# A change to a kernel

A Trainium2 kernel in raw Bass. Each change is traced through the code before it is run; then its result is given, and at the end why.

## The inputs

From the reference program:

~~~python
kernel_name = 'mk_seq_postln_d1_jaxref_r8_5db406'
~~~

The reference program's inputs, by name, type and shape:

~~~text
L0_attn_hidden_states: float32 [1, 2048, 128]
L0_attn_Wq: float32 [128, 256]
L0_attn_Wk: float32 [128, 256]
L0_attn_Wv: float32 [128, 1024]
L0_attn_Wo: float32 [1024, 128]
L0_ffn_P_w: float32 [64, 128]
L0_ffn_U1: float32 [12, 64]
L0_ffn_U2: float32 [12, 64]
L0_ffn_U3: float32 [12, 64]
L0_ffn_W1: float32 [12, 128, 128]
L0_ffn_W2: float32 [12, 128, 128]
L0_ffn_b2: float32 [12, 128]
~~~

## The kernel

This version passes the check below. Parts that the changes do not touch are left out, as marked.

~~~python
from contextlib import ExitStack
import numpy as np
import concourse.bass as bass
from concourse import mybir
F32 = mybir.dt.float32
BF16 = mybir.dt.bfloat16
F32R = mybir.dt.float32r
ALU = mybir.AluOpType
ACT = mybir.ActivationFunctionType
AX_X = mybir.AxisListType.X
T, D = 2048, 128
NH, DK, DV = 16, 16, 64
P = 128
NCH = T // P
BODY = 4
NIT = NCH // BODY
PAIR = 2 * P
GRP = 512
NA = DK + 1
NF = NA * (NA + 1) // 2
NX = NF - P
KFW = P + 32
DE = DV + 1
VW = DE + 1
HALVES = (slice(0, P // 2), slice(P // 2, P))
HPG = 4
NG = NH // HPG
HPB = 7
EPS_Z, EPS_LN = 1e-12, 1e-5
NPIECE = 6
Q_PARTS = (0, 1, 0, 2, 0, 1)
K_PARTS = (0, 0, 1, 0, 2, 1)
KS = NPIECE * DK
NE, NR, TOPK = 12, 3, 3
EU = 4
NU = NE // EU
ZW = NE + 5
SENT = 3.0e38
def shape_constants():
# ... lines 40 to 48 left out
    stacked = np.zeros((KS, NF), np.float32)
    for part in range(3):
        r = Q_PARTS.index(part) * DK
        stacked[r:r + DK] = form
    c = np.zeros((P, 2 * P + P + 32 + 4), np.float32)
# ... lines 54 to 62 left out
    sentinels = np.tile(-SENT / 2.0 ** np.arange(5, dtype=np.float32), (P, NR, 1)).astype(np.float32)
    return c, sentinels
def count(it, k, per, extra):
    return it * (BODY * per) + (k * per + extra)
def row(tile, it, k):
    if isinstance(it, int):
        return tile[:, it * BODY + k]
    return tile[:, bass.ds(it * BODY + k, 1)].squeeze(1)
def columns(tile, it, k):
    if isinstance(it, int):
        return tile[:, (it * BODY + k) * P:(it * BODY + k + 1) * P]
    return tile[:, bass.ds(it * (BODY * P) + k * P, P)]
def block_kernel(nc, x, xT, wqk, wkv, wo, p_w, uT, w1T, w2T, b2, consts, sents, out):
    parts_dram = nc.dram_tensor("qk_parts", [3, 2, NH * DK, T], BF16, kind="Internal").ap()
    with ExitStack() as ctx:
        def sb(name, shape, dt=F32):
            return ctx.enter_context(nc.sbuf_tensor(name, shape, dt))
        def sem(name):
            return ctx.enter_context(nc.semaphore(name))
        bank = [ctx.enter_context(nc.psum_tensor(f"bank{b}", [P, 512], F32)) for b in range(8)]
        state_bank, prep_bank, out_bank = bank[0:3], bank[3:6], bank[6:8]
        x_all = sb("x_all", [P, NCH, D])
        xT_all = sb("xT_all", [D, T])
        wqk_sb = sb("wqk_sb", [D, 2 * NH * DK])
        w_raw = sb("w_raw", [D, NE * D])
        wkv_sb = w_raw[:, 0:NH * DV + NH * DK]
        wkv_hi, wkv_lo = (sb(f"wkv_{n}", [D, NH * DV + NH * DK], F32R) for n in ("hi", "lo"))
        wo_sb = sb("wo_sb", [P, NH * DV // P, D])
        cst = sb("cst", [P, 3 * P + 36])
# ... lines 92 to 113 left out
        qx = sb("qx", [P, NG, P])
        sq = sb("sq", [P, NH, P])
        at = sb("at", [P, NH, P])
        v1 = sb("v1", [P, NH, VW])
        k2 = sb("k2", [P, NH, 2 * NA])
        ksum = sb("ksum", [P, NH])
        kdiag = sb("kdiag", [P, NH, NA])
        kf = sb("kf", [P, NH, KFW])
        st = sb("st", [P, NH, VW])
        sx = sb("sx", [P, NG, HPG, DE])
        den = sb("den", [P, NH])
        rden = sb("rden", [P, NH])
        yn = sb("yn", [P, NH, DV])
        yT = sb("yT", [P, NH * DV // P, P])
        res = sb("res", [P, D])
        stats = sb("stats", [P, 6])
        mv = sb("mv", [P, 2])
        table_probe = sb("table_probe", [P, 1])
        sd = sb("sd", [P, 1])
        rs = sb("rs", [P, 1])
        x1c = sb("x1c", [P, D])
        x1T = sb("x1T", [D, P])
        zc = sb("zc", [P, NR, ZW])
        top = sb("top", [P, NR, 8])
        zm = sb("zm", [P, NR, ZW])
        with ExitStack() as room:
            def part_tile(name, dt=BF16):
                return room.enter_context(nc.sbuf_tensor(name, [P, 4, GRP], dt))
            hi = [part_tile(f"hi{b}") for b in range(2)]
            mid = [part_tile(f"mid{b}") for b in range(2)]
            low = [part_tile(f"low{b}") for b in range(2)]
            rem = part_tile("rem", F32)
        w1_hi, w1_lo, w2_hi, w2_lo = (sb(n, [D, NE * D], F32R) for n in ("w1_hi", "w1_lo", "w2_hi", "w2_lo"))
        xb = [sb(f"xb{b}", [D, P]) for b in range(BODY)]
        xb_hi, xb_lo = ([sb(f"xb_{n}{b}", [D, P], F32R) for b in range(2)] for n in ("hi", "lo"))
        acc1, acc2 = sb("acc1", [P, 2, D]), sb("acc2", [P, 2, D])
        ostats = sb("ostats", [P, 6])
        half1, half2 = sb("half1", [P, 2, D]), sb("half2", [P, 2, D])
        hsum = [sb(f"hsum{b}", [P, D]) for b in range(2)]
        pair1, pair2 = sb("pair1", [P, D]), sb("pair2", [P, D])
        with ExitStack() as room:
            q_st, k_st = ([room.enter_context(nc.sbuf_tensor(f"{n}_st{b}", [KS, NH, PAIR], BF16)) for b in range(2)]
                          for n in "qk")
        prod1, prod2 = sb("prod1", [P, EU, D]), sb("prod2", [P, EU, D])
        rest1, rest2 = sb("rest1", [P, D]), sb("rest2", [P, D])
        hh = [sb(f"hh{b}", [P, D]) for b in range(2)]
        c3b2 = sb("c3b2", [P, D])
        hT = sb("hT", [P, P])
        hT_hi, hT_lo = sb("hT_hi", [P, P], F32R), sb("hT_lo", [P, P], F32R)
        cT = sb("cT", [P, P])
        omv_c = sb("omv_c", [P, 2])
        omv, osd, ors = sb("omv", [P, NCH, 2]), sb("osd", [P, NCH]), sb("ors", [P, NCH])
        in_qk, in_xT, in_kv, in_cst, in_routers, in_x, in_wo, in_w1, in_w2, in_b2 = (
            sem(f"loaded_{n}") for n in ("wqk_and_first_x", "xT", "wkv", "consts", "routers", "x", "wo", "w1", "w2", "b2"))
        proj_done, hi_ready, rem_ready = sem("proj_done"), sem("hi_ready"), sem("rem_ready")
        mid_ready_a, mid_ready_v = sem("mid_ready_scalar"), sem("mid_ready_vector")
        low_ready, low_ready_g = sem("low_ready"), sem("low_ready_gpsimd")
        stored = [[sem(f"parts_stored{b}_{n}") for n in "qk"] for b in range(2)]
        stacked = [sem(f"stacked{b}") for b in range(2)]
        init_v, init_g = sem("init_vector"), sem("init_gpsimd")
        qf_done, qx_done, s_done, kv_done = sem("qf_done"), sem("qx_done"), sem("s_done"), sem("kv_done")
# ... lines 175 to 184 left out
        x1t_saved, wkv_ready = sem("x1t_saved"), sem("wkv_parts_ready")
        N_INIT_V, N_INIT_G = 4, 7
        SPLIT = (slice(0, NCH - BODY), slice(NCH - BODY, NCH))
        STORED = 3 * 16
        mix_step, sh_ready, ex_ready, mix_ready = (sem(n) for n in ("mix_step", "sh_ready", "ex_ready", "mix_ready"))
        cw_ready, l1_done, l2_done, turned, took = (sem(n) for n in ("cw_ready", "l1_done", "l2_done", "turned", "took"))
        xb_loaded = [sem(f"xb_loaded{b}") for b in range(BODY)]
        b2_ready = sem("b2_ready")
        xhi_ready, xlo_ready = sem("x1T_hi_ready"), sem("x1T_lo_ready")
        w_hi_ready, w_lo_ready, hlo_ready = sem("w_hi_ready"), sem("w_lo_ready"), sem("hidden_lo_ready")
        b2_done, mixed1, mixed2, prod1_ready, prod2_ready = (sem(n) for n in ("b2_done", "mixed1", "mixed2", "prod1_ready", "prod2_ready"))
        hsum_ready, h_ready, half1_ready, half2_ready = (sem(n) for n in ("hsum_ready", "h_ready", "half1_ready", "half2_ready"))
        sum_step, rest2_ready, pair2_ready = (sem(n) for n in ("sum_step", "rest2_ready", "pair2_ready"))
        ysum_ready, ovar_ready, osd_ready, ors_ready, oc_ready, ostep = (sem(n) for n in ("ysum_ready", "ovar_ready", "osd_ready", "ors_ready", "oc_ready", "ostep"))
        out_saved = sem("out_saved")
        DVE_E = 2 * EU
        with nc.Block() as block:
            @block.sync
            def _(sp):
                sp.dma_start(wqk_sb[:], wqk).then_inc(in_qk, 16)
                sp.dma_start(xT_all[:, 0:GRP], xT[:, 0:GRP]).then_inc(in_qk, 16)
                sp.dma_start(xT_all[:, GRP:T], xT[:, GRP:T]).then_inc(in_xT, 16)
                sp.dma_start(cst[:], consts).then_inc(in_cst, 16)
                sp.dma_start(wkv_sb, wkv).then_inc(in_kv, 16)
                sp.dma_start(pw_sb[:], p_w).then_inc(in_routers, 16)
                sp.dma_start(uT_sb[:], uT).then_inc(in_routers, 16)
                sp.dma_start(sent_sb[:], sents).then_inc(in_routers, 16)
                def store_parts(g):
                    for which in range(2):
                        sp.wait_ge(low_ready, g + 2)
                        sp.wait_ge(low_ready_g, 3 * g + (4, 6)[which])
                        for part, tile in enumerate((hi, mid, low)):
                            dst = parts_dram[part, which, :, g * GRP:(g + 1) * GRP].rearrange("(t p) n -> p t n", p=P)
                            sp.dma_start(dst, tile[g % 2][:, 2 * which:2 * which + 2, :]).then_inc(stored[g % 2][which], 16)
                def load_pair(b, p):
                    for which, (dst, parts) in enumerate(((q_st[b], Q_PARTS), (k_st[b], K_PARTS))):
                        for j, part in enumerate(parts):
                            src = parts_dram[part, which, :, bass.ds(p * PAIR, PAIR)]
                            sp.dma_start(dst[j * DK:(j + 1) * DK, :, :],
                                         src.rearrange("(h i) n -> i h n", i=DK)).then_inc(stacked[b], 16)
                store_parts(0)
                store_parts(1)
                for which in range(2):
                    sp.wait_ge(stored[0][which], STORED * 2)
                load_pair(0, 0)
                load_pair(1, 1)
                store_parts(2)
                store_parts(3)
                sp.dma_start(x_all[:], x.rearrange("(c p) d -> p c d", p=P)).then_inc(in_x, 16)
                sp.dma_start(wo_sb[:], wo.rearrange("(t p) d -> p t d", p=P)).then_inc(in_wo, 16)
                for b in range(2):
                    for which in range(2):
                        sp.wait_ge(stored[b][which], STORED * 3)
                sp.wait_ge(wkv_ready, 2)
                sp.dma_start(w_raw[:], w1T).then_inc(in_w1, 16)
                with sp.Fori(0, NIT - 1) as it:
                    for b in range(2):
                        sp.wait_ge(s_done, count(it, 2 * b + 2, NG, 0))
                        load_pair(b, it * 2 + (2 + b))
                def stage(it, k):
                    sp.dma_start(xb[k % BODY][:], columns(x1T_all, it, k)).then_inc(xb_loaded[k % BODY], 16)
                sp.wait_ge(w_lo_ready, 1)
                sp.dma_start(w_raw[:], w2T).then_inc(in_w2, 16)
                sp.wait_ge(x1t_saved, BODY + 1)
                for k in range(BODY):
                    stage(0, k)
                sp.wait_ge(x1t_saved, NCH + 1)
                with sp.Fori(0, NIT - 1) as it:
                    for k in range(BODY):
                        sp.wait_ge(xlo_ready, count(it, k, 1, 1))
                        stage(it, k + BODY)
                for g in range(NIT):
                    sp.wait_ge(oc_ready, BODY * (g + 1))
                    sp.dma_start(out[g * BODY * P:(g + 1) * BODY * P, :].rearrange("(c p) d -> p c d", p=P),
                                 x1_all[:, g * BODY:(g + 1) * BODY, :]).then_inc(out_saved, 16)
                sp.wait_ge(out_saved, 16 * NIT)
            @block.tensor
            def _(pe):
                pe.wait_ge(in_qk, 32)
                with pe.Fori(0, T // GRP // 2) as gg:
                    for b in range(2):
                        if b == 1:
                            pe.wait_ge(in_xT, 16)
                        for t in range(4):
                            pe.wait_ge(rem_ready, gg * 8 + (4 * b + t + 1))
                            nc.tensor.matmul(bank[4 * b + t][:], wqk_sb[:, t * P:(t + 1) * P],
                                             xT_all[:, bass.ds(gg * (2 * GRP) + b * GRP, GRP)],
                                             start=True, stop=True).then_inc(proj_done, 1)
                pe.wait_ge(init_g, N_INIT_G)
                pe.wait_ge(rem_ready, 4 * (T // GRP) + 4)
                for b in range(3):
                    nc.tensor.matmul(state_bank[b][:], zeros[:, 0:P], zeros[:], start=True, stop=True)
                pe.wait_ge(rem_ready, 4 * (T // GRP) + 6)
                pe.wait_ge(init_v, 1)
                def query_features(it, k, g):
                    b, off = (k // 2) % 2, (k % 2) * P
                    nc.tensor.matmul(prep_bank[g % 3][:], form_bf[0:KS, 0:P],
                                     q_st[b][:, HPG * g:HPG * g + HPG, off:off + P],
                                     start=True, stop=True).then_inc(qf_done, 1)
                def query_rest(it, k):
                    b, off = (k // 2) % 2, (k % 2) * P
                    for j in range(HPG):
                        mm = nc.tensor.matmul(prep_bank[1][32 * j:32 * j + 32, :], form_bf[0:KS, P:P + 32],
                                              q_st[b][:, j:NH:HPG, off:off + P], start=True, stop=True)
                    mm.then_inc(qx_done, 1)
                def scores(it, k, g):
                    b, off = (k // 2) % 2, (k % 2) * P
                    for j in range(HPG):
                        h = HPG * g + j
                        mm = nc.tensor.matmul(prep_bank[(5 + g) % 3][:, j * P:(j + 1) * P],
                                              k_st[b][:, h, off:off + P], q_st[b][:, h, off:off + P],
                                              start=True, stop=True)
                    mm.then_inc(s_done, 1)
                def keys_values(it, k, u):
                    n = 512 if u < 2 else NH * DK
                    for i, (xp, wp) in enumerate(((x_hi, wkv_hi), (x_hi, wkv_lo), (x_lo, wkv_hi))):
                        mm = nc.tensor.matmul(prep_bank[u][:, 0:n], xp[:], wp[:, u * 512:u * 512 + n],
                                              start=(i == 0), stop=(i == 2))
                    mm.then_inc(kv_done, 1)
# ... lines 304 to 315 left out
                def prep_rest(it, k):
                    pe.wait_ge(qf_ready, count(it, k, NG, 2))
                    query_rest(it, k)
                def prep_scores(it, k, g):
                    if g < 2:
                        pe.wait_ge(qf_ready, count(it, k, NG, 3 + g))
                    elif g == 2:
                        pe.wait_ge(qx_ready, count(it, k, 1, 1))
                    else:
                        pe.wait_ge(sq_ready, count(it, k, NG, 1))
                    scores(it, k, g)
                def prep_kv(it, k, u):
                    pe.wait_ge(sq_ready, count(it, k, NG, 2 + u))
                    if u == 0:
                        pe.wait_ge(xc_ready, count(it, k, 2, 2))
                    keys_values(it, k, u)
# ... lines 332 to 369 left out
                def grow_rest(it, k):
                    for h in range(NH):
                        g, j = h // HPG, h % HPG
                        o = state_bank[2][32 * j:32 * j + 32, (2 + g) * DE:(2 + g) * DE + VW]
                        mm = nc.tensor.matmul(o, kf[:, h, P:KFW], v1[:, h, :], start=False, stop=True,
                                              skip_group_check=True)
                    mm.then_inc(st_done, 1)
                def turn_y(it, k, u):
                    ob = out_bank[(9 * k + 4 + u) % 2]
                    pe.wait_ge(yn_ready, count(it, k, NG, 4 if u else 3))
                    for j in range(4):
                        y2 = yn[:].rearrange("p h e -> p (h e)")
                        mm = nc.tensor.transpose(ob[:, j * P:(j + 1) * P], y2[:, (4 * u + j) * P:(4 * u + j + 1) * P], ident)
                    mm.then_inc(yt_done, 1)
                def project_y(it, k):
                    ob = out_bank[(9 * k + 6) % 2]
                    if k == 0:
                        pe.wait_ge(in_wo, 16)
                    pe.wait_ge(yt_ready, count(it, k, 2, 2))
                    for j in range(8):
                        mm = nc.tensor.matmul(ob[:, 0:D], yT[:, j, :], wo_sb[:, j, :], start=(j == 0), stop=(j == 7))
                    mm.then_inc(wo_done, 1)
                def turn_x1(it, k):
                    ob = out_bank[(9 * k + 7) % 2]
                    pe.wait_ge(x1_ready, count(it, k, 1, 1))
                    nc.tensor.transpose(ob[:, 0:P], x1c[:], ident).then_inc(x1t_done, 1)
                def route(it, k):
                    ob = out_bank[(9 * k + 8) % 2]
                    pe.wait_ge(x1t_ready, count(it, k, 1, 2))
                    nc.tensor.matmul(ob[:, 0:P], x1T[:], route_w[:], start=True, stop=True).then_inc(z_done, 1)
# ... lines 400 to 427 left out
                for u in (0, 2, 1):
                    prep_kv(0, 0, u)
                pe.wait_ge(rem_ready, 4 * (T // GRP) + 8)
                pe.wait_ge(in_routers, 16 * 3)
                nc.tensor.matmul(out_bank[0][:, 0:NR * NE], pw_sb[:], uT_sb[:], start=True, stop=True).then_inc(rw_done, 1)
# ... lines 433 to 435 left out
                for k in range(BODY - 1):
                    chunk(NIT - 1, k)
                def in_parts(dst, hi, lo, w_hi, w_lo, u):
                    cols = slice(u * EU * D, (u + 1) * EU * D)
                    nc.tensor.matmul(dst[:], hi[:], w_hi[:, cols], start=True, stop=False)
                    nc.tensor.matmul(dst[:], hi[:], w_lo[:, cols], start=False, stop=False)
                    return nc.tensor.matmul(dst[:], lo[:], w_hi[:, cols], start=False, stop=True)
                def first(it, k, units):
                    pe.wait_ge(xhi_ready, count(it, k, 1, 1))
                    pe.wait_ge(xlo_ready, count(it, k, 1, 1))
                    for u in units:
                        if u == 2:
                            pe.wait_ge(prod1_ready, count(it, k, 1, 1))
                        else:
                            pe.wait_ge(mixed1, count(it, k, DVE_E, EU * (u + 1)))
                        in_parts(bank[u], xb_hi[k % 2], xb_lo[k % 2], w1_hi, w1_lo, u).then_inc(l1_done, 1)
                def turn(it, k):
                    pe.wait_ge(took, count(it, k, 3, 3))
                    pe.wait_ge(h_ready, count(it, k, 1, 1))
                    pe.wait_ge(cw_ready, count(it, k, 1, 1))
                    nc.tensor.transpose(bank[6][:, 0:P], hh[k % 2][:], ident)
                    nc.tensor.transpose(bank[6][:, P:2 * P], cw[k % BODY][:], ident).then_inc(turned, 1)
                def second(it, k):
                    pe.wait_ge(took, count(it, k, 3, 6))
                    pe.wait_ge(prod2_ready, count(it, k, 1, 1))
                    pe.wait_ge(mixed2, count(it, k, DVE_E, 2))
                    pe.wait_ge(hlo_ready, count(it, k, 1, 1))
                    nc.tensor.matmul(bank[7][:, 0:D], cT[:], b2_sb[:], start=True, stop=True).then_inc(b2_done, 1)
                    for u in (2, 0, 1):
                        if u < 2:
                            pe.wait_ge(mixed2, count(it, k, DVE_E, EU * (u + 1)))
                        in_parts(bank[3 + u], hT_hi, hT_lo, w2_hi, w2_lo, u).then_inc(l2_done, 1)
                def step_behind(it, k, left):
                    if left >= 2:
# ... lines 470 to 485 left out
                turn_x1(*last)
                first(0, 1, (2, 0))
                route(*last)
                first(0, 1, (1,))
                pe.wait_ge(in_b2, 16)
                pe.wait_ge(z_ready, NCH + 1)
                turn(0, 0)
                second(0, 0)
                with pe.Fori(0, NIT - 1) as it:
                    for k in range(BODY):
                        step_behind(it, k, BODY)
                for k in range(BODY):
                    step_behind(NIT - 1, k, BODY - 1 - k)
            @block.scalar
            def _(act):
                def part(t, dst, src, ready):
                    nc.scalar.activation(dst[:, t, :], src, ACT.Copy).then_inc(ready, 1)
                act.sem_inc(st_ready, 1)
                act.sem_inc(v_ready, 2)
                act.sem_inc(x1t_ready, 1)
                for b in range(2):
                    for which in range(2):
                        act.sem_inc(stored[b][which], STORED)
                def high(g, t):
                    act.wait_ge(proj_done, 4 * g + t + 1)
                    act.wait_ge(stored[g % 2][t // 2], (g // 2 + 1) * STORED)
                    part(t, hi[g % 2], bank[4 * (g % 2) + t][:], hi_ready)
                def middle(g, t):
                    act.wait_ge(rem_ready, 8 + 4 * g + t + 1)
                    part(t, mid[g % 2], rem[:, t, :], mid_ready_a)
                for g in range(T // GRP):
                    high(g, 0)
                    if g:
                        middle(g - 1, 3)
                    high(g, 1)
                    high(g, 2)
                    middle(g, 1)
                    high(g, 3)
                middle(T // GRP - 1, 3)
                act.wait_ge(in_cst, 16)
                def load_table(function):
                    nc.scalar.activation(table_probe[:], one_col, function)
                def query_squares(it, k, g):
                    act.wait_ge(qf_done, count(it, k, NG, g + 1))
                    nc.scalar.activation(qf[:, HPG * g:HPG * g + HPG, :], prep_bank[g % 3][:].rearrange("p (h n) -> p h n", h=HPG),
                                         ACT.Square, bias=main_bias).then_inc(qf_ready, 1)
                def rest_squares(it, k):
                    act.wait_ge(qx_done, count(it, k, 1, 1))
                    nc.scalar.activation(qx[:], prep_bank[1][:].rearrange("p (g n) -> p g n", g=NG),
                                         ACT.Square, bias=rest_bias).then_inc(qx_ready, 1)
                def score_squares(it, k, g, first=False):
                    act.wait_ge(s_done, count(it, k, NG, g + 1))
                    if not first:
                        act.wait_ge(at_ready, count(it, k, NG, g - 3))
                    nc.scalar.activation(sq[:, HPG * g:HPG * g + HPG, :], prep_bank[(5 + g) % 3][:].rearrange("p (h n) -> p h n", h=HPG),
                                         ACT.Square, bias=one_col, scale=0.25).then_inc(sq_ready, 1)
                def take_values(it, k, u):
                    act.wait_ge(kv_done, count(it, k, 3, 2 * u + 1))
                    nc.scalar.activation(v1[:, 8 * u:8 * u + 8, 0:DV], prep_bank[u][:].rearrange("p (h e) -> p h e", e=DV),
                                         ACT.Copy).then_inc(v_ready, 1)
                def take_state(it, k, b):
                    act.wait_ge(st_done, count(it, k, 3, b + 1))
                    n = min(HPB, NH - HPB * b)
                    nc.scalar.activation(st[:, HPB * b:HPB * b + n, 0:DE],
# ... lines 550 to 557 left out
                def take_turned_y(it, k, u):
                    act.wait_ge(yt_done, count(it, k, 2, u + 1))
                    nc.scalar.activation(yT[:, 4 * u:4 * u + 4, :],
                                         out_bank[(9 * k + 4 + u) % 2][:].rearrange("p (j n) -> p j n", j=4),
                                         ACT.Copy).then_inc(yt_ready, 1)
                def deviation(it, k):
                    act.wait_ge(var_ready, count(it, k, 1, 1))
                    nc.scalar.activation(sd[:], mv[:, 1:2], ACT.Sqrt, bias=eps_col).then_inc(sd_ready, 1)
                def take_turned_x1(it, k):
                    act.wait_ge(x1t_done, count(it, k, 1, 1))
                    act.wait_ge(x1t_saved, count(it, k, 1, 1))
                    nc.scalar.activation(x1T[:], out_bank[(9 * k + 7) % 2][:, 0:P], ACT.Copy).then_inc(x1t_ready, 1)
                def routing_exp(half):
                    act.wait_ge(sh_ready, half + 1)
                    e = ex[:, SPLIT[half]].rearrange("p c r e -> p (c r e)")
                    nc.scalar.activation(e, e, ACT.Exp).then_inc(ex_ready, 1)
                def expert_weights_high(dst, loaded, piece):
                    if piece == 0:
                        act.wait_ge(loaded, 16)
                    cols = slice(piece * EU * D, (piece + 1) * EU * D)
                    cast = nc.scalar.activation(dst[:, cols], w_raw[:, cols], ACT.Copy)
                    if piece == NU - 1:
                        cast.then_inc(w_hi_ready, 1)
                def chunk(it, k, routing=False, weights=None):
                    n = k + 1
                    query_squares(it, n, 0)
                    if routing:
                        routing_exp(0)
                    for g in range(1, NG):
                        if weights:
                            expert_weights_high(*weights, g - 1)
                        query_squares(it, n, g)
                    take_state(it, k, 0)
                    rest_squares(it, n)
                    score_squares(it, n, 0)
                    take_turned_y(it, k, 0)
                    take_turned_y(it, k, 1)
                    score_squares(it, n, 1)
                    take_state(it, k, 1)
                    score_squares(it, n, 2)
                    score_squares(it, n, 3)
                    deviation(it, k)
                    take_state(it, k, 2)
                    take_turned_x1(it, k)
                    take_values(it, n, 0)
                    take_values(it, n, 1)
                for g in range(NG):
                    query_squares(0, 0, g)
                rest_squares(0, 0)
                for g in range(NG):
                    score_squares(0, 0, g, first=True)
                take_values(0, 0, 0)
                take_values(0, 0, 1)
                with act.Fori(0, NIT - 1) as it:
                    load_table(ACT.Sqrt)
                    for k in range(BODY):
                        chunk(it, k)
                load_table(ACT.Sqrt)
                for k in range(BODY - 1):
                    chunk(NIT - 1, k, routing=(k == 1), weights=((w1_hi, in_w1), None, (w2_hi, in_w2))[k])
                act.sem_inc(took, 3)
                act.sem_inc(prod1_ready, 1)
                act.sem_inc(prod2_ready, 1)
                def weigh(it, k, r, b, dst):
                    for j in range(EU):
                        e = (r * NE) + 2 * EU + j
                        last = nc.scalar.activation(dst[:, j, :], bank[b][:, j * D:(j + 1) * D], ACT.Copy,
                                                    scale=cw[k % BODY][:, e:e + 1])
                    return last
                def hidden_products(it, k):
                    act.wait_ge(cw_ready, count(it, k, 1, 1))
                    act.wait_ge(l1_done, count(it, k, NU, 1))
                    act.wait_ge(half1_ready, count(it, k, 1, 1))
                    weigh(it, k, 0, 2, prod1).then_inc(prod1_ready, 1)
                def output_products(it, k):
                    act.wait_ge(b2_done, count(it, k, 1, 1))
                    nc.scalar.activation(c3b2[:], bank[7][:, 0:D], ACT.Copy).then_inc(b2_ready, 1)
                    act.wait_ge(l2_done, count(it, k, NU, 1))
                    act.wait_ge(rest2_ready, count(it, k, 1, 1))
                    weigh(it, k, 1, 5, prod2).then_inc(prod2_ready, 1)
                def gelu(it, k):
                    act.wait_ge(hsum_ready, count(it, k, 1, 1))
                    nc.scalar.activation(hh[k % 2][:], hsum[k % 2][:], ACT.Gelu).then_inc(h_ready, 1)
                def take(it, k):
                    act.wait_ge(turned, count(it, k, 1, 1))
                    nc.scalar.activation(hT_hi[:], bank[6][:, 0:P], ACT.Copy).then_inc(took, 1)
                    nc.scalar.activation(hT[:], bank[6][:, 0:P], ACT.Copy).then_inc(took, 1)
                    nc.scalar.activation(cT[:], bank[6][:, P:2 * P], ACT.Copy).then_inc(took, 1)
                def deviations(half):
                    c = SPLIT[half]
                    act.wait_ge(ovar_ready, c.stop)
                    nc.scalar.activation(osd[:, c], omv[:, c, 1], ACT.Sqrt, bias=eps_col).then_inc(osd_ready, 1)
                def x1_high(it, k, earlier=True):
                    act.wait_ge(xb_loaded[k % BODY], (it + (k // BODY + 1)) * 16)
                    if earlier:
                        act.wait_ge(l1_done, count(it, k, NU, -NU))
                    nc.scalar.activation(xb_hi[k % 2][:], xb[k % BODY][:], ACT.Copy).then_inc(xhi_ready, 1)
# ... lines 655 to 659 left out
                    if left >= 2:
                        hidden_products(it, k + 2)
                    if left >= 3:
                        x1_high(it, k + 3)
                x1_high(0, 0, earlier=False)
                x1_high(0, 1, earlier=False)
                last = (NIT - 1, BODY - 1)
                take_turned_y(*last, 0)
                take_turned_y(*last, 1)
                deviation(*last)
                hidden_products(0, 0)
                take_turned_x1(*last)
                hidden_products(0, 1)
                x1_high(0, 2)
                gelu(0, 0)
                take(0, 0)
                routing_exp(1)
                with act.Fori(0, NIT - 1) as it:
                    load_table(ACT.Gelu)
                    for k in range(BODY):
                        expert_chunk(it, k, BODY)
                for k in range(BODY):
                    expert_chunk(NIT - 1, k, BODY - 1 - k)
                    if k == 1:
                        deviations(0)
                deviations(1)
            @block.vector
            def _(dve):
                dve.sem_inc(rem_ready, 8)
                dve.sem_inc(low_ready, 1)
                dve.sem_inc(k2_ready, 1)
                dve.sem_inc(z_ready, 1)
                dve.wait_ge(in_cst, 16)
                nc.vector.tensor_copy(form_bf[:], cst[:, 2 * P:3 * P + 32]).then_inc(init_v, 1)
                nc.vector.memset(route_w[:], 0.0).then_inc(init_v, 1)
                nc.vector.memset(k2[:, :, DK:2 * NA:NA], 1.0).then_inc(init_v, 1)
                with dve.Fori(0, T // GRP // 2) as gg:
                    def remainder(b, t):
                        dve.wait_ge(hi_ready, gg * 8 + (4 * b + t + 1))
                        if t == 0:
                            dve.wait_ge(low_ready, gg * 2 + (b + 1))
                        else:
                            dve.wait_ge(low_ready_g, gg * 6 + (3 * b + t))
                        nc.vector.tensor_tensor(rem[:, t, :], bank[4 * b + t][:], hi[b][:, t, :], ALU.subtract).then_inc(rem_ready, 1)
                    def middle(b, t):
                        dve.wait_ge(rem_ready, gg * 8 + (4 * b + t + 9))
                        nc.vector.tensor_copy(mid[b][:, t, :], rem[:, t, :]).then_inc(mid_ready_v, 1)
                    def lowest(b, t):
                        dve.wait_ge(mid_ready_v, gg * 4 + (2 * b + t // 2 + 1))
                        nc.vector.tensor_tensor(low[b][:, t, :], rem[:, t, :], mid[b][:, t, :], ALU.subtract).then_inc(low_ready, 1)
                    for b in range(2):
                        remainder(b, 0)
                        remainder(b, 1)
                        middle(b, 0)
                        remainder(b, 2)
                        lowest(b, 0)
                        middle(b, 2)
                        remainder(b, 3)
                dve.wait_ge(in_kv, 16)
                nc.vector.tensor_copy(wkv_hi[:], wkv_sb).then_inc(wkv_ready, 1)
                dve.wait_ge(wkv_ready, 1)
                nc.vector.tensor_tensor(wkv_lo[:], wkv_sb, wkv_hi[:], ALU.subtract).then_inc(wkv_ready, 1)
                PER = 17
                at_chunk = [0, 0, 0]
                def step(ins):
                    it, k, done = at_chunk
                    ins.then_inc(dve_step, 1)
                    at_chunk[2] = done + 1
                    dve.wait_ge(dve_step, count(it, k, PER, done + 1))
                def normalize(it, k, g):
                    ob = out_bank[(9 * k + g) % 2][:, 0:HPG * DE].rearrange("p (h e) -> p h e", e=DE)
                    heads = slice(HPG * g, HPG * g + HPG)
                    dve.wait_ge(y_done, count(it, k, NG, g + 1))
                    step(nc.vector.tensor_scalar(den[:, heads], ob[:, :, DV], 2 * EPS_Z, None, ALU.add))
                    step(nc.vector.reciprocal(rden[:, heads], den[:, heads]))
                    nc.vector.tensor_tensor(yn[:, heads, :], ob[:, :, 0:DV],
                                            rden[:, heads].unsqueeze(2).broadcast_to([P, HPG, DV]),
                                            ALU.mult).then_inc(yn_ready, 1)
                def mask_scores(it, k, g):
                    heads = slice(HPG * g, HPG * g + HPG)
                    dve.wait_ge(sq_ready, count(it, k, NG, g + 1))
                    nc.vector.scalar_tensor_tensor(out=at[:, heads, :], in0=sq[:, heads, :], scalar=1.0,
                                                   in1=mask.unsqueeze(1).broadcast_to([P, HPG, P]),
                                                   op0=ALU.add, op1=ALU.mult).then_inc(at_ready, 1)
                def take_keys(it, k):
                    kb = prep_bank[2][:, 0:NH * DK].rearrange("p (h i) -> p h i", i=DK)
                    dve.wait_ge(kv_done, count(it, k, 3, 2))
                    dve.wait_ge(kp_ready, count(it, k, 1, 1))
                    nc.vector.tensor_copy(k2[:, :, 0:DK], kb)
                    nc.vector.tensor_copy(k2[:, :, NA:NA + DK], kb).then_inc(k2_ready, 1)
                def key_diagonal(it, k):
# ... lines 751 to 754 left out
                    step(nc.vector.scalar_tensor_tensor(out=kdiag[:], in0=k2[:, :, 0:NA], scalar=2.0,
                                                               in1=ksum[:].unsqueeze(2).broadcast_to([P, NH, NA]),
                                                               op0=ALU.mult, op1=ALU.subtract))
                    step(nc.vector.tensor_tensor(kf[:, :, 0:NA], kdiag[:], k2[:, :, 0:NA], ALU.mult))
                    nc.vector.tensor_scalar(kf[:, :, DK], kf[:, :, DK], 1.0, None, ALU.add).then_inc(kd_ready, 1)
                def add_residual(it, k):
# ... lines 761 to 765 left out
                    step(nc.vector.bn_stats(stats[:], res[:]))
                    dve.sem_inc(passed, 1)
                    nc.vector.bn_aggr(mv[:], stats[:]).then_inc(var_ready, 1)
                def norm(it, k):
                    dve.wait_ge(sd_ready, count(it, k, 1, 1))
                    step(nc.vector.reciprocal(rs[:], sd[:]))
                    dve.wait_ge(x1_saved, count(it, k, 1, 1))
                    nc.vector.tensor_scalar(x1c[:], res[:], mv[:, 0:1], rs[:], ALU.subtract, ALU.mult).then_inc(x1_ready, 1)
                def take_routes(it, k):
                    dve.wait_ge(z_done, count(it, k, 1, 1))
                    nc.vector.tensor_copy(zc[:, :, 0:NE], out_bank[(9 * k + 8) % 2][:, 0:NR * NE].rearrange("p (r e) -> p r e", e=NE))\
                      .then_inc(z_ready, 1)
                def choose(it, k):
                    dve.wait_ge(z_ready, count(it, k, 1, 2))
                    dve.sem_inc(passed, 1)
                    for r in range(NR):
                        mx = nc.vector.max(out=top[:, r, :], in_=zc[:, r, 0:NE])
                    step(mx)
                    nc.vector.tensor_copy(row(zmax_all, it, k), top[:, :, 0])
                    step(nc.vector.tensor_copy(top[:, :, TOPK:8], sent_sb[:]))
                    dve.sem_inc(passed, 1)
                    for r in range(NR):
                        mr = nc.vector.match_replace(out=zm[:, r, :], in_to_replace=top[:, r, :], in_values=zc[:, r, :], imm_value=SENT)
# ... lines 789 to 791 left out
                def link(ins):
                    done[0] += 1
                    ins.then_inc(mix_step, 1)
                    dve.wait_ge(mix_step, done[0])
                done = [0]
                def routing_shift(half):
                    dve.wait_ge(zsaved, (NCH - BODY, NCH)[half])
                    c = ex[:, SPLIT[half]]
                    nc.vector.tensor_tensor(c.rearrange("p c r e -> p (c r) e"), z_all[:, SPLIT[half]].rearrange("p c r e -> p (c r) e"),
                                            zmax_all[:, SPLIT[half]].rearrange("p c r -> p (c r)").unsqueeze(2)
                                            .broadcast_to([P, c.shape[1] * NR, NE]), ALU.subtract).then_inc(sh_ready, 1)
                def routing_weights(half):
                    e, marked, mix = (t[:, SPLIT[half]].rearrange("p c r e -> p (c r) e") for t in (ex, zm_all, mix_all))
                    total, inverse = (t[:, SPLIT[half]].rearrange("p c r -> p (c r)") for t in (wsum, wr))
                    dve.wait_ge(ex_ready, half + 1)
                    link(nc.vector.scalar_tensor_tensor(out=mix, in0=marked, scalar=SENT, in1=e, op0=ALU.is_equal, op1=ALU.mult))
                    link(nc.vector.reduce_sum(total, mix, AX_X))
                    link(nc.vector.reciprocal(inverse, total))
                    nc.vector.tensor_tensor(mix, mix, inverse.unsqueeze(2).broadcast_to([P, mix.shape[1], NE]), ALU.mult).then_inc(mix_ready, 1)
                def expert_weights_low(hi, lo, n):
                    dve.wait_ge(w_hi_ready, n)
                    nc.vector.tensor_tensor(lo[:], w_raw[:], hi[:], ALU.subtract).then_inc(w_lo_ready, 1)
                def chunk(it, k, between=None):
                    n = k + 1
# ... lines 816 to 844 left out
                for k in range(BODY - 1):
                    chunk(NIT - 1, k, between=(lambda: (routing_shift(0), expert_weights_low(w1_hi, w1_lo, 1)),
                                               lambda: routing_weights(0),
                                               lambda: expert_weights_low(w2_hi, w2_lo, 2))[k])
                dve.sem_inc(mixed1, DVE_E)
                dve.sem_inc(mixed2, DVE_E)
                dve.sem_inc(ysum_ready, 1)
                def mixture(it, k, r, banks, done_sem, acc, mixed, experts, seeds=(None, None)):
                    if experts[0] == 0:
# ... lines 854 to 867 left out
                def hidden(it, k, experts, first=False):
                    if experts[0] == 0 and (not first or k):
                        dve.wait_ge(hsum_ready, count(it, k, 1, 0))
                    mixture(it, k, 0, bank[0:2], l1_done, acc1, mixed1, experts)
                def output_mixture(it, k):
                    dve.wait_ge(b2_ready, count(it, k, 1, 1))
                    mixture(it, k, 1, bank[3:5], l2_done, acc2, mixed2, range(DVE_E), seeds=(row(x1_all, it, k), c3b2[:]))
                    dve.wait_ge(mixed2, count(it, k, DVE_E, 2 * DVE_E))
                    nc.vector.tensor_tensor(pair2[:], acc2[:, 0, :], acc2[:, 1, :], ALU.add).then_inc(pair2_ready, 1)
                def output_total(it, k):
                    dve.wait_ge(pair2_ready, count(it, k, 1, 1))
                    dve.wait_ge(rest2_ready, count(it, k, 1, 2))
                    dve.sem_inc(passed, 1)
                    nc.vector.tensor_tensor(row(x1_all, it, k), pair2[:], rest2[:], ALU.add).then_inc(ysum_ready, 1)
                def output_stats(it, k):
                    dve.wait_ge(ysum_ready, count(it, k, 1, 2))
                    dve.sem_inc(passed, 1)
                    nc.vector.bn_stats(ostats[:], row(x1_all, it, k)).then_inc(ostep, 1)
                def output_variance(it, k):
                    dve.wait_ge(ostep, count(it, k, 2, 1))
                    dve.sem_inc(passed, 1)
                    nc.vector.bn_aggr(omv_c[:], ostats[:]).then_inc(ostep, 1)
                def keep_variance(it, k):
                    dve.wait_ge(ostep, count(it, k, 2, 2))
                    nc.vector.tensor_copy(row(omv, it, k), omv_c[:]).then_inc(ovar_ready, 1)
                def outputs(half):
                    c = SPLIT[half]
                    dve.wait_ge(osd_ready, half + 1)
                    nc.vector.reciprocal(ors[:, c], osd[:, c]).then_inc(ors_ready, 1)
                    dve.wait_ge(ors_ready, half + 1)
                    for i in range(c.start, c.stop):
                        nc.vector.tensor_scalar(x1_all[:, i], x1_all[:, i], omv[:, i, 0:1], ors[:, i:i + 1], ALU.subtract, ALU.mult)\
                          .then_inc(oc_ready, 1)
                def expert_chunk(it, k, left):
                    output_mixture(it, k)
                    for i, finish in enumerate((output_total, output_stats, output_variance, keep_variance)):
                        if left >= 2:
                            hidden(it, k + 2, range(2 * i, 2 * i + 2))
                        finish(it, k)
# ... lines 907 to 916 left out
                routing_shift(1)
                dve.wait_ge(x1_saved, NCH + 1)
                routing_weights(1)
                with dve.Fori(0, NIT - 1) as it:
                    for k in range(BODY):
                        expert_chunk(it, k, BODY)
                for k in range(BODY):
                    expert_chunk(NIT - 1, k, BODY - 1 - k)
                    if k == BODY - 2:
                        outputs(0)
                outputs(1)
            @block.gpsimd
            def _(pool):
                nc.gpsimd.memset(zeros[:], 0.0)
                nc.gpsimd.memset(st[:], 0.0).then_inc(init_g, 1)
                nc.gpsimd.memset(sx[:], 0.0).then_inc(init_g, 1)
                nc.gpsimd.memset(v1[:], 0.0).then_inc(init_g, 1)
                nc.gpsimd.memset(kf[:], 0.0).then_inc(init_g, 1)
                nc.gpsimd.memset(b2_sb[:], 0.0).then_inc(init_g, 1)
                for b in range(BODY):
                    ms = nc.gpsimd.memset(cw[b][:], 0.0)
                ms.then_inc(init_g, 1)
                pool.wait_ge(init_g, N_INIT_G - 1)
                nc.gpsimd.memset(v1[:, :, DV], 1.0).then_inc(init_g, 1)
                pool.sem_inc(kp_ready, 1)
                pool.sem_inc(x1_saved, 1)
                pool.sem_inc(x1t_saved, 1)
                pool.wait_ge(init_g, N_INIT_G)
                pool.dma_start(b2_sb[2 * NE:3 * NE, :], b2).then_inc(in_b2, 16)
                pool.sem_inc(low_ready_g, 3)
                with pool.Fori(0, T // GRP // 2) as gg:
                    for b in range(2):
                        for t in (1, 2, 3):
                            pool.wait_ge(mid_ready_v if t == 2 else mid_ready_a, gg * 4 + (2 * b + t // 2 + 1))
                            nc.gpsimd.tensor_tensor(low[b][:, t, :], rem[:, t, :], mid[b][:, t, :], ALU.subtract).then_inc(low_ready_g, 1)
                def take_x(it, k, first=False):
                    if not first:
                        pool.wait_ge(kv_done, count(it, k, 3, 0))
                    nc.gpsimd.tensor_copy(x_hi[:], columns(xT_all, it, k)).then_inc(xc_ready, 1)
                    pool.wait_ge(xc_ready, count(it, k, 2, 1))
                    pool.sem_inc(passed_g, 1)
                    nc.gpsimd.tensor_tensor(x_lo[:], columns(xT_all, it, k), x_hi[:], ALU.subtract).then_inc(xc_ready, 1)
                def key_products(it, k):
                    pool.wait_ge(k2_ready, count(it, k, 1, 2))
                    whole = k2[:]
                    ahead = bass.AP(whole.tensor, whole.offset + 1,
                                    [whole.ap[0], (2 * NA, NH), (1, NF // NA - 1), (1, NA)])
                    here = k2[:, :, 0:NA].unsqueeze(2).broadcast_to([P, NH, NF // NA - 1, NA])
                    out4 = kf[:, :, NA:NF].rearrange("p h (d i) -> p h d i", i=NA)
                    nc.gpsimd.tensor_tensor(out4, here, ahead, ALU.mult).then_inc(kp_ready, 1)
                def keep_x1(it, k):
                    pool.wait_ge(x1_ready, count(it, k, 1, 1))
                    nc.gpsimd.tensor_copy(row(x1_all, it, k), x1c[:]).then_inc(x1_saved, 1)
                    pool.wait_ge(x1t_ready, count(it, k, 1, 2))
                    nc.gpsimd.tensor_copy(columns(x1T_all, it, k), x1T[:]).then_inc(x1t_saved, 1)
                pool.wait_ge(in_qk, 32)
                pool.wait_ge(in_xT, 16)
                take_x(0, 0, first=True)
                pool.wait_ge(init_v, 3)
                key_products(0, 0)
                with pool.Fori(0, NIT - 1) as it:
                    for k in range(BODY):
                        take_x(it, k + 1)
                        keep_x1(it, k)
                        key_products(it, k + 1)
                for k in range(BODY - 1):
                    take_x(NIT - 1, k + 1)
                    keep_x1(NIT - 1, k)
                    key_products(NIT - 1, k + 1)
                pool.sem_inc(half1_ready, 1)
                pool.sem_inc(rest2_ready, 1)
                at_chunk = [0, 0, 0]
                def step(ins):
                    it, k, n = at_chunk
                    ins.then_inc(sum_step, 1)
                    at_chunk[2] = n + 1
                    pool.wait_ge(sum_step, BEFORE + count(it, k, PER, n + 1) if it is not None else n + 1)
                PER, BEFORE = 3, 4
                def hidden_low(it, k):
                    pool.wait_ge(took, count(it, k, 3, 5))
                    pool.wait_ge(l2_done, count(it, k, NU, 0))
                    nc.gpsimd.tensor_tensor(hT_lo[:], hT[:], hT_hi[:], ALU.subtract).then_inc(hlo_ready, 1)
                def x1_low(it, k):
                    pool.wait_ge(xhi_ready, count(it, k, 1, 1))
                    nc.gpsimd.tensor_tensor(xb_lo[k % 2][:], xb[k % BODY][:], xb_hi[k % 2][:], ALU.subtract).then_inc(xlo_ready, 1)
                def stage(it, k, first=False):
                    if first:
                        pool.wait_ge(mix_ready, 1)
                    else:
                        pool.wait_ge(mixed2, count(it, k, DVE_E, -2 * DVE_E))
                        pool.wait_ge(prod2_ready, count(it, k, 1, -2))
                    nc.gpsimd.tensor_copy(cw[k % BODY][:, 0:NR * NE], row(mix_all, it, k).rearrange("p r e -> p (r e)"))\
                      .then_inc(cw_ready, 1)
                def hidden_rest(it, k):
                    pool.wait_ge(prod1_ready, count(it, k, 1, 2))
                    step(nc.gpsimd.tensor_tensor(half1[:], prod1[:, 0:2, :], prod1[:, 2:4, :], ALU.add))
                    nc.gpsimd.tensor_tensor(rest1[:], half1[:, 0, :], half1[:, 1, :], ALU.add).then_inc(half1_ready, 1)
                def hidden_sum(it, k, first=False):
                    pool.wait_ge(mixed1, count(it, k, DVE_E, 2 * DVE_E))
                    step(nc.gpsimd.tensor_tensor(pair1[:], acc1[:, 0, :], acc1[:, 1, :], ALU.add))
                    pool.wait_ge(half1_ready, count(it, k, 1, 2))
                    if not first:
                        pool.wait_ge(h_ready, count(it, k, 1, -1))
                    nc.gpsimd.tensor_tensor(hsum[k % 2][:], pair1[:], rest1[:], ALU.add).then_inc(hsum_ready, 1)
                def output_rest(it, k):
                    pool.wait_ge(prod2_ready, count(it, k, 1, 2))
                    step(nc.gpsimd.tensor_tensor(half2[:], prod2[:, 0:2, :], prod2[:, 2:4, :], ALU.add))
                    pool.wait_ge(ysum_ready, count(it, k, 1, 1))
                    nc.gpsimd.tensor_tensor(rest2[:], half2[:, 0, :], half2[:, 1, :], ALU.add).then_inc(rest2_ready, 1)
                pool.wait_ge(in_w1, 16)
                pool.wait_ge(s_done, NG * NCH)
# ... lines 1028 to 1061 left out
def kernel(**inputs):
# ... lines 1063 to 1082 left out
    handles = [nc.dram_tensor(n, list(v.shape), F32, kind="ExternalInput").ap() for n, v in arrays.items()]
    out = nc.dram_tensor("out", [T, D], F32, kind="ExternalOutput").ap()
# ... lines 1085 to 1088 left out
~~~

## The check

Each version is built for the chip and then run in the instruction-level simulator with its race detector on. The run must end, and the outputs must be finite and agree with the reference within bounds. A version can fail by a data race, a semaphore race, a deadlock, NaN or inf, wrong values, a read of memory that it has not written, or a refusal by the build. The simulator fills memory that was never written with NaN and refuses most reads of bytes that still belong to an earlier tile.

## Change 1, to the kernel above

~~~diff
--- before.py
+++ after.py
@@ -142,7 +142,7 @@
             hi = [part_tile(f"hi{b}") for b in range(2)]
             mid = [part_tile(f"mid{b}") for b in range(2)]
             low = [part_tile(f"low{b}") for b in range(2)]
-            rem = part_tile("rem", F32)
+            rem = [part_tile(f"rem{b}", F32) for b in range(2)]
         w1_hi, w1_lo, w2_hi, w2_lo = (sb(n, [D, NE * D], F32R) for n in ("w1_hi", "w1_lo", "w2_hi", "w2_lo"))
         xb = [sb(f"xb{b}", [D, P]) for b in range(BODY)]
         xb_hi, xb_lo = ([sb(f"xb_{n}{b}", [D, P], F32R) for b in range(2)] for n in ("hi", "lo"))
@@ -211,8 +211,8 @@
                 sp.dma_start(sent_sb[:], sents).then_inc(in_routers, 16)
                 def store_parts(g):
                     for which in range(2):
-                        sp.wait_ge(low_ready, g + 2)
-                        sp.wait_ge(low_ready_g, 3 * g + (4, 6)[which])
+                        sp.wait_ge(low_ready, g + 3)
+                        sp.wait_ge(low_ready_g, 3 * g + (7, 9)[which])
                         for part, tile in enumerate((hi, mid, low)):
                             dst = parts_dram[part, which, :, g * GRP:(g + 1) * GRP].rearrange("(t p) n -> p t n", p=P)
                             sp.dma_start(dst, tile[g % 2][:, 2 * which:2 * which + 2, :]).then_inc(stored[g % 2][which], 16)
@@ -512,7 +512,7 @@
                     part(t, hi[g % 2], bank[4 * (g % 2) + t][:], hi_ready)
                 def middle(g, t):
                     act.wait_ge(rem_ready, 8 + 4 * g + t + 1)
-                    part(t, mid[g % 2], rem[:, t, :], mid_ready_a)
+                    part(t, mid[g % 2], rem[g % 2][:, t, :], mid_ready_a)
                 for g in range(T // GRP):
                     high(g, 0)
                     if g:
@@ -686,7 +686,7 @@
             @block.vector
             def _(dve):
                 dve.sem_inc(rem_ready, 8)
-                dve.sem_inc(low_ready, 1)
+                dve.sem_inc(low_ready, 2)
                 dve.sem_inc(k2_ready, 1)
                 dve.sem_inc(z_ready, 1)
                 dve.wait_ge(in_cst, 16)
@@ -700,13 +700,13 @@
                             dve.wait_ge(low_ready, gg * 2 + (b + 1))
                         else:
                             dve.wait_ge(low_ready_g, gg * 6 + (3 * b + t))
-                        nc.vector.tensor_tensor(rem[:, t, :], bank[4 * b + t][:], hi[b][:, t, :], ALU.subtract).then_inc(rem_ready, 1)
+                        nc.vector.tensor_tensor(rem[b][:, t, :], bank[4 * b + t][:], hi[b][:, t, :], ALU.subtract).then_inc(rem_ready, 1)
                     def middle(b, t):
                         dve.wait_ge(rem_ready, gg * 8 + (4 * b + t + 9))
-                        nc.vector.tensor_copy(mid[b][:, t, :], rem[:, t, :]).then_inc(mid_ready_v, 1)
+                        nc.vector.tensor_copy(mid[b][:, t, :], rem[b][:, t, :]).then_inc(mid_ready_v, 1)
                     def lowest(b, t):
                         dve.wait_ge(mid_ready_v, gg * 4 + (2 * b + t // 2 + 1))
-                        nc.vector.tensor_tensor(low[b][:, t, :], rem[:, t, :], mid[b][:, t, :], ALU.subtract).then_inc(low_ready, 1)
+                        nc.vector.tensor_tensor(low[b][:, t, :], rem[b][:, t, :], mid[b][:, t, :], ALU.subtract).then_inc(low_ready, 1)
                     for b in range(2):
                         remainder(b, 0)
                         remainder(b, 1)
@@ -943,12 +943,12 @@
                 pool.sem_inc(x1t_saved, 1)
                 pool.wait_ge(init_g, N_INIT_G)
                 pool.dma_start(b2_sb[2 * NE:3 * NE, :], b2).then_inc(in_b2, 16)
-                pool.sem_inc(low_ready_g, 3)
+                pool.sem_inc(low_ready_g, 6)
                 with pool.Fori(0, T // GRP // 2) as gg:
                     for b in range(2):
                         for t in (1, 2, 3):
                             pool.wait_ge(mid_ready_v if t == 2 else mid_ready_a, gg * 4 + (2 * b + t // 2 + 1))
-                            nc.gpsimd.tensor_tensor(low[b][:, t, :], rem[:, t, :], mid[b][:, t, :], ALU.subtract).then_inc(low_ready_g, 1)
+                            nc.gpsimd.tensor_tensor(low[b][:, t, :], rem[b][:, t, :], mid[b][:, t, :], ALU.subtract).then_inc(low_ready_g, 1)
                 def take_x(it, k, first=False):
                     if not first:
                         pool.wait_ge(kv_done, count(it, k, 3, 0))
~~~

### Trace

1. The diff, hunk by hunk.
 - Allocation: `rem` becomes `rem[0]` and `rem[1]`, each `[P, 4, GRP]` F32, 8192 B per partition.
 - `store_parts`: the waits become `low_ready >= g + 3` and `low_ready_g >= 3g + (7, 9)`.
 - ScalarE `middle`: reads `rem[g % 2]`.
 - VectorE preload: `low_ready` starts from 2.
 - VectorE `remainder`, `middle`, `lowest`: use `rem[b]`.
 - GpSimd: `low_ready_g` is preloaded with 6, and the subtract reads `rem[b]`.

2. VectorE reuse count. Group g = 2*gg + b waits `low_ready, gg * 2 + (b + 1)`, which is g+1, before `remainder(b, 0)`.
 - Groups 0 and 1 need 1 and 2, and the preload of 2 meets both. Each has its own fresh `rem` tile.
 - Group 2 needs 3, the increment of `lowest` for group 0, the last reader of `rem[0][:, 0, :]`.
 - Group 3 needs 4, which is group 1's `lowest`.
 The distance of two groups matches the two tiles.

3. GpSimd reuse count. `remainder(b, t)` for t>0 waits 3g+t.
 - Group 1 waits 4, 5, 6, met by the preload of 6.
 - Group 2 waits 7, 8, 9: group 0's subtracts for t = 1, 2, 3. Each followed `mid_ready_v` or `mid_ready_a`, so the mid copy from that slice is complete as well.
 - Group 3 waits 10, 11, 12, from group 1.
 The preload is a `sem_inc` on the same semaphore and queue as the later increments. Same-slice reads and rewrites are closed by these waits.

4. Store counts. Group 0 needs `low_ready` 3 = 2+1 and `low_ready_g` 7 (t=1), then 9 (t=3). Group 3 needs 6 = 2+4, then 16 and 18 = 6+12. Final values are exactly 6 and 18, so no printed wait lies above its total.

5. Could `hi`, `mid` or `low` now be overwritten too early, since `rem` no longer holds the next group back? `high(g, t)` waits `stored[g % 2][t // 2], (g // 2 + 1) * STORED`. For group 2 that is 96: the preload of 48 plus three completed stores of group 0. Every `remainder` needs `hi_ready`, so mid and low of group 2 follow that wait too. The PSUM bank reuse still rests on `rem_ready`, whose counts did not change. This closes.

6. Could the pipeline block? ScalarE issues `high(1,0)`, then `middle(0,3)`, which needs `rem_ready >= 12`. VectorE reaches that with `remainder(0,3)`, preceded by `lowest(0,0)` and `middle(0,2)`, whose inputs come from group 0. `high(2,0)` needs group 0 stored, and the SP stores group 0 without a load ahead of it. `high(3, t)` needs group 1 stored, and `store_parts(1)` precedes the SP's `load_pair` calls. No cycle appears.

7. Placement is the remaining matter. The part tiles live in `with ExitStack() as room:`, which closes before `w1_hi`. The later tensors therefore take the same bytes. Call the first byte of that room 0.
 - `hi`, `mid`, `low`: six tiles of 4*512*2 = 4096 B, bytes 0 to 24576.
 - Before the change: `rem` 24576 to 32768.
 - After it: `rem[0]` 24576 to 32768, `rem[1]` 32768 to 40960.

8. The tensors allocated after the room closes, again from byte 0:
 - `w1_hi, w1_lo, w2_hi, w2_lo`: 4 * 6144 = 24576, to 24576.
 - `xb`: 4 * 512, to 26624. `xb_hi, xb_lo`: four tiles of 512, to 28672.
 - `acc1, acc2`: 2048, to 30720. `ostats`: 24, to 30744.
 - `half1, half2`: 2048, to 32792. `hsum`: 1024, to 33816. `pair1, pair2`: 1024, to 34840.
 - The second room then starts: `q_st0` is 16*256*2 = 8192 B, 34840 to 43032.
 The old room ended at 32768, more than 2 KiB before `q_st[0]`. The new one ends at 40960, so `rem[1]` and `q_st[0]` share 34840 to 40960, 6120 B, on the 96 partitions of `q_st[0]`. Rounding `ostats` up to a small alignment shifts this by some bytes only.

9. Which parts overlap? In `rem[1]` it is bytes 2072 to 8192: nearly all of t=1, and all of t=2 and t=3. In `q_st[0]` it is the first 6120 B, heads 0 to 11 at 512 B a head.

10. Is something ordering the two uses? SP runs `store_parts(0)`, `store_parts(1)`, waits `stored[0][which], STORED * 2`, then runs `load_pair(0, 0)`, which writes `q_st[0]`. Group 1's reads of `rem[1]` are over by then, because `store_parts(1)` waited for `low_ready` 4 and `low_ready_g` 10 and 12. Group 3 is still to come. `store_parts(2)` and `store_parts(3)` stand after the loads in the SP's program.

11. Group 3 on VectorE is gg=1, b=1: `nc.vector.tensor_tensor(rem[b][:, t, :], ...)` waits `hi_ready >= 12 + t + 1` and, for t=1, `low_ready_g >= 10`. Through `high(3, t)` it also follows group 1's stores. None of these is an increment of `stacked[0]`, which is what the loads signal. VectorE therefore writes `rem[1]` slices 1 to 3 with nothing placing it against the DMA writes of `q_st[0]`. GpSimd and ScalarE reads of `rem[1]` for group 3 are unordered with those DMAs too.

12. Could the loaded queries be consumed before group 3 arrives? TensorE waits `rem_ready` 20 and 22 before its preparation work, in group 3's range, so the pair must survive group 3's writes. It would not: either the DMA damages the remainders or the remainders replace the query parts. The Trainium skill's DMA page says the ordering available is the completion semaphore, awaited before the dependent access, and no such wait exists here.

13. Other sharers: `half2`, `hsum` and `pair1/2` also fall in `rem[1]`, but are written in the expert phase, after all group work. The `w1_hi` and `xb` bytes are where they were. The peak of the second stack lies beyond 40960 (four 8 KiB staging tiles follow), so the change adds no space at the peak. The omitted `prep_group` and `chunk` bodies are TensorE/VectorE work and cannot order step 11's VectorE writes after these DMAs, since the printed group loop comes first.

14. Weighing: the semaphore arithmetic is consistent and no hang is expected. The extra 8 KiB stretches the scoped room under `q_st[0]`, whose first load overlaps group 3 with no ordering on any schedule. The race detector should report this before any wrong values are compared. The forecast is a data race between the `q_st[0]` load and the `rem[1]` accesses of group 3.

Verdict before the run: it fails with a data race (chance of passing: 4 in 100).

### Result

The version failed with a data race.

~~~text
RaceCondition: Single-core race (core 0)
WRITE(rem1) without proper synchronization with prior op WRITE(q_st0) that updates stacked0 to 16, but this WRITE only waited on stacked0 >= 0. The prior op is SDMA packets on HWDGE queue of SP (qSPDynamicHW) engines 0,1,2,3,4,5,6,7,8,9,10,11,12,13,14,15 (#20 on engine 0).
Prior Instruction I-82 :  SP DMACopy wait:S[parts_stored0_k]>=96 out=[dt.bfloat16@q_st0_set:[[4096, 16], [256, 16], [1, 256]]] in=[dt.bfloat16@qk_parts_set:[[2048, 16], [32768, 16], [1, 256]]] queue=qSPDynamicHW mode=Copy oob_is_err=True cce_op=AluOpType.bypass single_packet=False ant_dge_precooked=True  update:S[stacked0]+=16
Current Instruction I-3261 : DVE TensorTensor wait:S[low_ready_gpsimd]>=R[DVE_tmp_3258] out=[dt.float32@rem1_set+512:[[2048, 128], [1, 512]]] in=[dt.float32@bank5_set:[[512, 128], [1, 512]], dt.bfloat16@hi1_set+512:[[2048, 128], [1, 512]]] op=AluOpType.subtract  update:S[rem_ready]++1
~~~

## Trying a fix

Steps 8 to 11 found it. I-82 is `load_pair(0, 0)` writing `q_st0`; I-3261 is group 3's `remainder(1, 1)` writing `rem1` and `bank5` feeds it. `stacked0 >= 0` confirms the missing wait. Loading pair 0 after `store_parts(3)` supplies the order without more space.

~~~diff
--- before.py
+++ after.py
@@ -227,8 +227,8 @@
                 for which in range(2):
                     sp.wait_ge(stored[0][which], STORED * 2)
-                load_pair(0, 0)
                 load_pair(1, 1)
                 store_parts(2)
                 store_parts(3)
+                load_pair(0, 0)
                 sp.dma_start(x_all[:], x.rearrange("(c p) d -> p c d", p=P)).then_inc(in_x, 16)
                 sp.dma_start(wo_sb[:], wo.rearrange("(t p) d -> p t d", p=P)).then_inc(in_wo, 16)
~~~

`store_parts(3)` awaits `low_ready` 6 and `low_ready_g` 16 and 18, which together follow every access to `rem[1]`. The group loops never need `q_st[0]`, so no cycle should arise, and the space total is unchanged. By step 8's offsets `q_st[1]` starts at about 43032, past 40960, so its early load is disjoint. The remaining risk is an overlap or count in the left-out lines. Chance of passing: 88 in 100.

The patched version passed the check.

The run confirms that placing the pair 0 load after `store_parts(3)` clears the reported race, and the check, not a chip, found no second fault behind it. The patch cures the fault and keeps both `rem` tiles. Pair 0's load is no longer issued before the waits of `store_parts(2)` and `store_parts(3)`, so it cannot run beside the last splitting of group 3; it can still be in flight beside the stores, since SP does not await their completion before issuing it. It also delays the `k_st[0]` load, which by step 8's offsets starts at 51224, clear of `rem[1]`; splitting `load_pair` could leave that half early.

## Why change 1 failed

The rule comes from the code's allocation scopes: a closed scope's bytes return to later allocations, so where two tensors share bytes, their conflicting uses need an order, here by a wait or a chain of waits. Before the change the single `rem` ended more than 2 KiB before `q_st[0]`, so an early load touched no remainder and needed no such wait.

A chip would be exposed too: the Trainium skill's DMA page gives the completion semaphore as the ordering, and group 3's accesses to `rem[1]` do not await it; nor does the load wait for them. Corrupted queries or remainders are possible; not run.

The trace in hindsight. The forecast was right, by the right cause. Steps 7 to 11 decided it; the wait values recount correctly, and the offsets and the 6120 B overlap do so up to the rounding that step 8 leaves open.

Step 12, "It would not: either the DMA damages the remainders or the remainders replace the query parts", is false as a certainty: if the load lands after group 3's last access, both survive. It also puts both waits "in group 3's range"; `rem_ready` 20 = 8 + 12 is the end of group 2, and only 22 falls in group 3.

Step 6, "without a load ahead of it", is false: eight input loads precede `store_parts(0)`, though SP waits on none.

Step 13 touched the left-out `prep_group` and `chunk`, but the verdict does not rest on them. Its list of other sharers is incomplete: the second room closes too, so `prod1`, `prod2`, `rest1`, `rest2` and `hh` start again where `q_st[0]` did and also fall in `rem[1]`, `hh[1]` all but its last few bytes. In the printed code they too are used only in the expert phase.

To carry over. When a tensor in a closed allocation scope grows, sum the bytes of the tensors allocated after the scope and find which now overlap it. For each new pair, look for a wait that orders their accesses, especially a prefetch DMA issued before the scope's last use.
